# A change to a kernel

A Trainium2 kernel in raw Bass. Each change is traced through the code before it is run; then its result is given, and at the end why.

## The kernel

This version passes the check below. Parts that the changes do not touch are left out, as marked.

~~~python
from contextlib import ExitStack
import concourse.bass as bass
from concourse import mybir
ALU = mybir.AluOpType
ACT = mybir.ActivationFunctionType
F32 = mybir.dt.float32
F32R = mybir.dt.float32r
BF16 = mybir.dt.bfloat16
F8 = mybir.dt.float8e4
AX_X = mybir.AxisListType.X
P = 128
HEADS = 16
# ... lines 13 to 18 left out
def adaln_block(nc, x, wq, bq, wk, bk, wv, bv, wo, bo, wf, bf, cond, wmod, out):
    B, L, D = x.shape
    NT = L // P
    NC = D // P
    DH = D // HEADS
    HC = HEADS // NC
    INV_SCALE = 1.0 / float(DH) ** 0.5
    NB = D // BLOCK
    MODS = wmod.shape[1] // D
    assert P % DH == 0 and L == 512 and D == 256
    OFFS = [0]
    while 2 * max(OFFS[-1], 1) < L or OFFS[-1] == 0:
        OFFS.append(max(1, 2 * OFFS[-1]))
    NO = len(OFFS)
    assert NO == 10
    SLOT = [2 * (n % 4) + n // 4 for n in range(8)] + [8, 10]
# ... lines 35 to 41 stand in the diff
    REST_AT = ORDER.index(REST)
    SETS = [[0, 1, 2, 3], [4, 5, 6, 7], [8, 9]]
    A, BB, RING = 0, 1, 2
    NRING = 4
    MERGE = NO
    ADDS = [1, 2, 3, 4, 5, 6, MERGE, 7, 8, 9]
    INTO_A = [2, 4, 6, 7, 8, 9, MERGE]
    NADD = len(ADDS)
# ... lines 50 to 55 left out
    rows_dram = nc.dram_tensor("mod_rows", [B, NROWS, D], F32, kind="Internal")
    cols_dram = nc.dram_tensor("mod_cols", [B, P, 2 * NC], F32, kind="Internal")
    bias_dram = nc.dram_tensor("gated_biases", [B, NSPLIT, 2, D], BF16, kind="Internal")
    bq_dram = nc.dram_tensor("q_bias_rows", [1, NSPLIT, D], BF16, kind="Internal")
    with ExitStack() as ctx:
        def sb(name, shape, dt=F32):
            return ctx.enter_context(nc.sbuf_tensor(name, shape, dt))
        def sem(name):
# ... lines 64 to 69 stand in the diff
        minus_half = sb("minus_half", [P, NT])
        ones3 = sb("ones3", [NSPLIT, L], BF16)
        w_raw = sb("w_raw", [P, 5, NC, D])
# ... lines 73 to 81 left out
        siluT = sb("siluT", [P, NC, B])
        pv_buf = sb("pv_buf", [P, RING + NRING, NC, L])
        wmod_sb = pv_buf[:, 0:3, :, :].rearrange("p a c l -> p (a c l)").rearrange("p (k n) -> p k n", k=NC)
        mod = pv_buf[0:B, 3:5, :, :].rearrange("p a c l -> p (a c l)")[:, 0:MODS * D].rearrange("b (m n) -> b m n", n=D)
        split8 = sb("split8", [B, NSPLIT, 2, D], BF16)
# ... lines 87 to 89 left out
        cols8 = sb("cols8", [P, B, 2 * NC])
# ... lines 91 to 95 left out
        x_norm = sb("x_norm", [P, NT, D])
        dump = sb("dump", [P, NT, D])
        hT = sb("hT", [P, NC, L])
        kT = sb("kT", [P, 2, NC, L])
        vT = sb("vT", [P, 2, NC, L])
# ... lines 101 to 104 left out
        sum2, negmean2, sq2, var2, rstd2, shift2 = (sb(nm, [P, NT]) for nm in
                                                    ("sum2", "negmean2", "sq2", "var2", "rstd2", "shift2"))
        stats2 = sb("stats2", [P, NT, 6])
# ... lines 108 to 123 stand in the diff
        wf_g = sb("wf_g", [P, NC, D])
        x_res = sb("x_res", [P, NT, D])
        x1 = sb("x1", [P, NX1, NT, D])
# ... lines 127 to 133 left out
        xd = zq[:, :].rearrange("p (t c) -> p t c", c=D)
        xdT = sb("xdT", [P, NC, L])
        outb = sb("outb", [P, NT, D])
        cond_sb, cond_e, cond_r, silu = (h2[0:B, i, :] for i in range(NT))
        brow = zq[0:B, 0:2 * D].rearrange("b (i c) -> b i c", c=D)
        bq_row, bq_rest = (zq[0:1, i * D:i * D + D] for i in (2, 3))
        sgn, mag = outb[0:B, 0:2, :], outb[0:B, 2:4, :]
        gated8, rest8 = (xdT[0:B, i, :].rearrange("b (i c) -> b i c", c=D) for i in range(2))
# ... lines 142 to 151 left out
        s_const = sem("constants_made")
# ... lines 153 to 156 left out
        s_wTe = sem("weights_transposed")
# ... lines 158 to 174 left out
        s_xnorm = sem("x_norm_ready")
        s_hTp = sem("hT_in_psum")
        s_hT = sem("hT_ready")
        s_q = sem("q_in_psum")
        s_kp = sem("k_in_psum")
        s_k = sem("k_ready")
        s_vp = sem("v_in_psum")
        s_v = sem("v_ready")
        s_prod = sem("qk_products_ready")
        s_sp = sem("scores_in_psum")
        s_s = sem("scores_ready")
        s_T = sem("scores_by_token")
        s_sm = sem("softmax_dve_step")
        s_max = sem("max_ready")
        s_em = sem("exp_of_max_ready")
        s_d = sem("scores_less_max")
        s_e = sem("exps_ready")
        s_w = sem("weights_normalised")
        s_hi = sem("weights_high_part")
        s_lo = sem("weights_split")
# ... lines 195 to 198 left out
        s_pv = sem("pv_product_done")
# ... lines 200 to 213 left out
        s_xdT = sem("xdT_ready")
        s_ffp = sem("ffn_in_psum")
# ... lines 216 to 222 stand in the diff
        NPOST = 3
        NSM = 5
        TILE = [(t // 2, (t % 2) * D) for t in range(NT)]
        LAST = B - 1
        STEPS = range(-3, B + 3)
        def has(i):
            return 0 <= i < B
        def upto(i):
            return min(max(i, 0), B)
        def by_token(ps):
            return ps[:, :, :].rearrange("p k (t c) -> p (k t) c", c=D)
        def over(small, n):
            return small.unsqueeze(2).broadcast_to([small.shape[0], small.shape[1], n])
        def ring(n):
            return pv_buf[:, RING + (n - 1) % NRING]
        def adds_before(b, n):
            return NADD * b + ADDS.index(n) + 1
        def last_adds(n):
            return NADD * LAST + LAST_POOL.index(n) + 1
        def modulate(engine, ops, b):
            engine.wait_ge(s_rowm, 16 * b + 16)
            engine.wait_ge(s_x1n, b + 1)
            ops.tensor_tensor(x1_norm[:, :, :], x1_norm[:, :, :], rows_mod[:, 0:1, :].broadcast_to([P, NT, D]),
                              ALU.mult).then_inc(s_mod, 1)
# ... lines 247 to 249 left out
            ops.tensor_tensor(h2[:, :, :], x1_norm[:, :, :], rows_mod[:, 1:2, :].broadcast_to([P, NT, D]),
                              ALU.add).then_inc(s_h2, 1)
        block = ctx.enter_context(nc.Block())
        @block.sync
        def _(sp):
# ... lines 255 to 258 left out
            for i, bias in enumerate((bk, bv)):
                sp.dma_start(bias_rows[NC * i:NC * i + NC, :], bias.rearrange("(c p) -> c p", p=P)).then_inc(s_small, 16)
# ... lines 261 to 274 left out
            sp.dma_start(brow[:, 0, :], bo.partition_broadcast(B)).then_inc(s_brow, 16)
            sp.dma_start(brow[:, 1, :], bf.partition_broadcast(B)).then_inc(s_brow, 16)
            sp.dma_start(x_res[:, :, :], tokens(x[0])).then_inc(s_xres, 16)
            sp.wait_ge(s_bqout, 16)
            sp.dma_start(bias_q[:, :], bq_dram.ap()[0]).then_inc(s_bq, 16)
            def load_x(b):
# ... lines 281 to 287 stand in the diff
                    sp.wait_ge(s_h2, b)
                sp.dma_start(rows_mod[:, :, :], rows_dram.ap()[b, CB:SB + 1].partition_broadcast(P)).then_inc(s_rowm, 16)
# ... lines 290 to 308 left out
            def store(b):
                sp.wait_ge(s_outb, 2 * b + 2)
# ... lines 311 to 350 left out
            sp.wait_ge(s_out, 16 * B)
        @block.gpsimd
        def _(pool):
            nc.gpsimd.memset(ident[:, :], 0.0).then_inc(s_const, 1)
            pool.wait_ge(s_const, 1)
            nc.gpsimd.affine_select(out=ident[:, :], in_=ident[:, :], compare_op=ALU.not_equal, fill=1.0, base=0,
                                    pattern=[[-1, P]], channel_multiplier=1).then_inc(s_const, 1)
            nc.gpsimd.memset(tie[:, :], TIE_DOWN).then_inc(s_const, 1)
            nc.gpsimd.memset(minus_half[:, :], -0.5).then_inc(s_const, 1)
            nc.gpsimd.memset(sel_sum[:, :, :, :], 1.0).then_inc(s_const, 1)
            nc.gpsimd.memset(ones3[:, :], 1.0).then_inc(s_const, 1)
            pool.wait_ge(s_const, 6)
            n = 6
            for half_ in range(2):
                for c in range(NC):
                    base = 16 * half_ + HC * c
                    v = sel_sum[:, half_, c, :]
                    nc.gpsimd.affine_select(out=v, in_=v, compare_op=ALU.is_ge, fill=0.0, base=DH * base,
                                            pattern=[[-DH, 32]], channel_multiplier=1).then_inc(s_const, 1)
                    n += 1
                    pool.wait_ge(s_const, n)
                    nc.gpsimd.affine_select(out=v, in_=v, compare_op=ALU.is_ge, fill=0.0, base=DH - 1 - DH * base,
                                            pattern=[[DH, 32]], channel_multiplier=-1).then_inc(s_const, 1)
                    n += 1
            assert n == CONST_SUM
            nc.gpsimd.memset(sel_bc_f[:, :, :, :], 0.0).then_inc(s_const, 1)
            for part in range(2):
                pool.wait_ge(s_const, CONST_SUM + 1 + part)
                v = sel_bc_f[:, :, :, :].rearrange("p s c (g k) -> p s (c g) k", k=DH)
                nc.gpsimd.affine_select(out=v, in_=v, compare_op=ALU.not_equal, fill=1.0, base=-16 * part,
                                        pattern=[[-32, 4], [-1, HEADS], [0, DH]],
# ... lines 382 to 387 stand in the diff
                pool.wait_ge(s_split, 1)
                nc.gpsimd.tensor_tensor(rest8[:, :, :], gated8[:, :, :], split8[:, 0], ALU.subtract).then_inc(s_split, 1)
# ... lines 390 to 392 left out
                nc.gpsimd.tensor_tensor(rest8[:, :, :], rest8[:, :, :], split8[:, 1], ALU.subtract).then_inc(s_split, 1)
                pool.wait_ge(s_split, 4)
                nc.gpsimd.tensor_copy(split8[:, 2], rest8[:, :, :]).then_inc(s_split, 1)
            def gate_projection(b):
                pool.wait_ge(s_rowga, 16 * b + 16)
                if b == 0:
                    pool.wait_ge(s_wTe, 4)
                else:
                    pool.wait_ge(s_yp, b)
                nc.gpsimd.tensor_tensor(wo_g[:, :, :], wT[:, 3, :, :],
                                        row_ga[:, :, :].broadcast_to([P, NC, D]), ALU.mult).then_inc(s_wog, 1)
            def gate_ffn(b):
                pool.wait_ge(s_rowgb, 16 * b + 16)
                if b == 0:
                    pool.wait_ge(s_wTe, 5)
                else:
                    pool.wait_ge(s_ffp, 2 * b)
                nc.gpsimd.tensor_tensor(wf_g[:, :, :], wT[:, 4, :, :],
                                        row_gb[:, :, :].broadcast_to([P, NC, D]), ALU.mult).then_inc(s_wfg, 1)
            def rstd_before(b):
                pool.wait_ge(s_var1, b + 1)
                if b > 0:
                    pool.wait_ge(s_xnorm, b)
                nc.gpsimd.tensor_tensor(rstd1[:, :], var1[:, :], minus_half[:, :], ALU.pow).then_inc(s_rs1, 1)
                pool.wait_ge(s_rs1, NRS1 * b + 1)
                nc.gpsimd.tensor_tensor(shift1[:, :], negmean1[:, :], rstd1[:, :], ALU.mult).then_inc(s_rs1, 1)
            def rstd_after(b):
# ... lines 420 to 422 left out
                nc.gpsimd.tensor_tensor(shift2[:, :], negmean2[:, :], rstd2[:, :], ALU.mult).then_inc(s_rs2, 1)
            def add(b, n):
                i = ADDS.index(n)
                to_a = n in INTO_A
                o = 0 if n == MERGE else OFFS[n]
                if n != MERGE:
                    pool.wait_ge(s_pv, NO * b + n + 1)
                if to_a:
                    pool.wait_ge(s_acc0, b + 1)
                if i:
                    pool.wait_ge(s_add, NADD * b + i)
                dst = pv_buf[:, A if to_a else BB, :, o:L]
                src = pv_buf[:, BB] if n == MERGE else ring(n)
                nc.gpsimd.tensor_tensor(dst, dst, src[:, :, o:L], ALU.add).then_inc(s_add, 1)
            def add_last(n):
                pool.wait_ge(s_pv, NO * LAST + n + 1)
                if n == LAST_POOL[0]:
                    pool.wait_ge(s_acc0, LAST + 1)
# ... lines 441 to 443 left out
                dst = pv_buf[:, A, :, o:L]
                nc.gpsimd.tensor_tensor(dst, dst, ring(n)[:, :, o:L], ALU.add).then_inc(s_add, 1)
            for b in STEPS:
                if b == 0:
                    split_gated_biases()
                if has(b - 2) and b - 2 != LAST:
                    modulate(pool, nc.gpsimd, b - 2)
                if has(b - 3):
# ... lines 452 to 461 stand in the diff
                    for n in ADDS[3:]:
                        add(b, n)
                if b == LAST:
# ... lines 465 to 467 left out
                if b - 1 == LAST:
                    rstd_after(LAST)
        @block.tensor
        def _(pe):
            pe.wait_ge(s_const, 3)
            pe.wait_ge(s_cset, 3)
            for k in range(NC):
                mm = nc.tensor.transpose(ps23[:, 0, B * k:B * k + B], silu[:, P * k:P * k + P], ident[0:B, 0:B])
            mm.then_inc(s_pset, 1)
            def modulation(dst, j):
                for k in range(NC):
                    mm = nc.tensor.matmul(dst, siluT[:, k, :], wmod_sb[:, k, 512 * j:512 * j + 512],
                                          start=(k == 0), stop=(k == NC - 1))
                return mm
            pe.wait_ge(s_aset, 2)
            pe.wait_ge(s_wmod[0], 16)
            modulation(ps45[0:B, 0, :], 0).then_inc(s_pset, 1)
            pe.wait_ge(s_cset, 5)
            for j in range(2 * NC):
                mm = nc.tensor.transpose(ps23[:, 1, B * j:B * j + B], mod[:, j // NC, P * (j % NC):P * (j % NC) + P],
                                         ident[0:B, 0:B])
            pe.wait_ge(s_small, 32)
            mm = nc.tensor.transpose(ps23[:, 1, 64:64 + 2 * NC], bias_rows[:, :], ident[0:2 * NC, 0:2 * NC])
            mm.then_inc(s_pset, 1)
            def weight_transposes(i):
                if i < 4:
                    pe.wait_ge(s_w_in[i], 16)
                if i == 3:
# ... lines 496 to 503 stand in the diff
                                                 ident[:, :])
                mm.then_inc(s_pset, 1)
            def other_modulation():
                pe.wait_ge(s_wmod[1], 16)
                pe.wait_ge(s_wTe, 2)
                modulation(ps67[0:B, 0, :], 1)
# ... lines 510 to 529 stand in the diff
                    mm = nc.tensor.matmul(ps23[:, j, :], wT[:, 1, k, P * j:P * j + P], hT[:, k, :],
                                          start=(k == 0), stop=(k == NC - 1))
                mm.then_inc(s_kp, 1)
            def q_rows(b):
                if b == 0:
                    pe.wait_ge(s_bq, 16)
                    pe.wait_ge(s_const, 6)
                else:
                    pe.wait_ge(s_prod, NO * b)
                for j in range(NC):
                    nc.tensor.matmul(ps01[:, j, :], bias_q[:, P * j:P * j + P], ones3[:, :], start=True, stop=False)
                    for k in range(NC):
                        mm = nc.tensor.matmul(ps01[:, j, :], wT[:, 0, k, P * j:P * j + P], hT[:, k, :],
                                              start=False, stop=(k == NC - 1))
                mm.then_inc(s_q, 1)
            def v_rows(b, j):
                if b == 0:
                    pe.wait_ge(s_k, NC)
                else:
                    pe.wait_ge(s_wr, CHUNKS * (b - 1) + (3, 2)[j])
                for k in range(NC):
                    mm = nc.tensor.matmul(ps23[:, j, :], wT[:, 2, k, P * j:P * j + P], hT[:, k, :],
                                          start=(k == 0), stop=(k == NC - 1))
                mm.then_inc(s_vp, 1)
# ... lines 554 to 571 stand in the diff
                pe.wait_ge(s_s, 2 * b + 2)
                if b == 0:
                    pe.wait_ge(s_cset, SETUP_MOD)
# ... lines 575 to 590 stand in the diff
                for t in range(NT):
                    mm = nc.tensor.transpose(
                        dst[:, P * t:P * t + P],
                        w_split[:, t, 4 * j:4 * j + 4, :, :].bitcast(F32).rearrange("p s a h -> p (s a h)"),
                        ident[:, :])
                mm.then_inc(s_wrp, 1)
            def broadcast(b, k):
# ... lines 598 to 612 stand in the diff
                    if ORDER[k - 2] == REST:
                        pe.wait_ge(s_acc0, b + 1)
                    else:
                        pe.wait_ge(s_pv, NO * b + ORDER[k - 2] + 1)
                pe.wait_ge(s_wr, CHUNKS * b + s // 4 + 1)
                for c in range(NC):
                    mm = nc.tensor.matmul(ps[:, c, :], sel_bc[:, s % 4, c, :], w_rows[:, s // 4, :],
                                          start=True, stop=True)
                mm.then_inc(s_bc, 1)
            def project(b):
                pe.wait_ge(s_batt, 16 * b + 16)
                if has(b + 1):
                    pe.wait_ge(s_d, b + 2)
                else:
                    pe.wait_ge(s_pv, NO * b + NO - 1)
                for k2 in range(2):
                    nc.tensor.matmul(ps67[:, k2, :].rearrange("p (t c) -> p t c", c=D), ones3[:, 0:P],
                                     bias_att[:, :].unsqueeze(1).broadcast_to([NSPLIT, 2, D]), start=True, stop=False)
                pe.wait_ge(s_wog, b + 1)
                def add_up(part, last):
                    for t in range(NT):
                        k2, col = TILE[t]
                        for k in range(NC):
                            mm = nc.tensor.matmul(ps67[:, k2, col:col + D], pv_buf[:, part, k, P * t:P * t + P],
                                                  wo_g[:, k, :], start=False,
                                                  stop=last and t % 2 == 1 and k == NC - 1)
                    return mm
                if b == LAST:
# ... lines 641 to 643 left out
                    mm = add_up(BB, True)
                else:
                    pe.wait_ge(s_add, NADD * (b + 1))
                    mm = add_up(A, True)
# ... lines 648 to 662 stand in the diff
                        pe.wait_ge(s_outb, 2 * b)
                else:
                    pe.wait_ge(s_outb, 2 * b + 1)
                nc.tensor.matmul(ps23[:, 0, :].rearrange("p (t c) -> p t c", c=D), ones3[:, 0:P],
                                 bias_ffn[:, :].unsqueeze(1).broadcast_to([NSPLIT, 2, D]), start=True, stop=False)
                pe.wait_ge(s_xdT, b + 1)
                pe.wait_ge(s_wfg, b + 1)
                for t in (2 * half_, 2 * half_ + 1):
                    col = TILE[t][1]
                    for k in range(NC):
                        mm = nc.tensor.matmul(ps23[:, 0, col:col + D], xdT[:, k, P * t:P * t + P], wf_g[:, k, :],
                                              start=False, stop=(t % 2 == 1 and k == NC - 1))
                mm.then_inc(s_ffp, 1)
            for b in STEPS:
                main, pre, ahead, post = has(b), has(b + 1), has(b + 2), has(b - 3)
# ... lines 678 to 681 left out
                if post:
# ... lines 683 to 685 left out
                if has(b - 1):
                    project(b - 1)
                if main:
                    weight_rows(b, 0)
                    weight_rows(b, 1)
                    broadcast(b, 0)
                    weight_rows(b, 2)
                    broadcast(b, 1)
                if pre:
                    v_rows(b + 1, 1)
                if main:
                    broadcast(b, 2)
                if pre:
                    v_rows(b + 1, 0)
# ... lines 700 to 731 stand in the diff
                    broadcast(b, 10)
                if pre:
                    scores_by_token(b + 1)
        @block.scalar
        def _(act):
            act.wait_ge(s_cond, 16)
            nc.scalar.activation(cond_e[:, :], cond_sb[:, :], ACT.Exp, scale=-1.0).then_inc(s_aset, 1)
            act.wait_ge(s_pset, 1)
            nc.scalar.activation(siluT[:, :, :], ps23[:, 0, 0:NC * B].rearrange("p (k b) -> p k b", b=B),
# ... lines 741 to 747 stand in the diff
                    ins = nc.scalar.activation(dst[:, t, :], src[:, t, :], ACT.Identity,
                                               scale=rstd[:, t:t + 1], bias=shift[:, t:t + 1])
                ins.then_inc(done, 1)
            def sums_before(b):
                act.wait_ge(s_xin, 16 * b + 16)
                for t in range(NT):
                    ins = nc.scalar.activation(dump[:, t, :], x_in[:, t, :], ACT.Identity, accum_out=sum1[:, t:t + 1])
                ins.then_inc(s_ln1, 1)
            def squares_before(b):
# ... lines 757 to 759 left out
                nc.scalar.activation(negmean1[:, :], sum1[:, :], ACT.Copy, scale=-1.0 / D).then_inc(s_ln1, 1)
                act.wait_ge(s_ln1, NLN1 * b + 2)
                for t in range(NT):
                    ins = nc.scalar.activation(dump[:, t, :], x_in[:, t, :], ACT.Square, bias=negmean1[:, t:t + 1],
                                               accum_out=sq1[:, t:t + 1])
                ins.then_inc(s_ln1, 1)
                act.wait_ge(s_ln1, NLN1 * b + 3)
                nc.scalar.activation(var1[:, :], sq1[:, :], ACT.Copy, scale=1.0 / D, bias=LN_EPS).then_inc(s_var1, 1)
            def norm_before(b):
                act.wait_ge(s_rs1, NRS1 * (b + 1))
                if b > 0:
                    act.wait_ge(s_hTp, b)
                norm(x_in, x_norm, rstd1, shift1, s_xnorm)
            def sums_after(b):
                act.wait_ge(s_x1, b + 1)
                for t in range(NT):
                    ins = nc.scalar.activation(dump[:, t, :], x1[:, b % NX1, t, :], ACT.Identity,
                                               accum_out=sum2[:, t:t + 1])
                ins.then_inc(s_ln2, 1)
            def squares_after(b):
# ... lines 780 to 782 left out
                nc.scalar.activation(negmean2[:, :], sum2[:, :], ACT.Copy, scale=-1.0 / D).then_inc(s_ln2, 1)
                act.wait_ge(s_ln2, NLN2 * b + 2)
                for t in range(NT):
                    ins = nc.scalar.activation(dump[:, t, :], x1[:, b % NX1, t, :], ACT.Square,
                                               bias=negmean2[:, t:t + 1], accum_out=sq2[:, t:t + 1])
                ins.then_inc(s_ln2, 1)
                act.wait_ge(s_ln2, NLN2 * b + 3)
                nc.scalar.activation(var2[:, :], sq2[:, :], ACT.Copy, scale=1.0 / D, bias=LN_EPS).then_inc(s_var2, 1)
            def norm_after(b):
                act.wait_ge(s_rs2, NRS2 * (b + 1))
# ... lines 793 to 812 stand in the diff
                                     bias=bias_cols[:, j:j + 1]).then_inc(s_k, 1)
            def evacuate_v(b):
                if b > 1:
                    act.wait_ge(s_pv, NO * (b - 1))
                    act.wait_ge(s_acc0, b - 1)
                for i, c in enumerate((1, 0)):
                    act.wait_ge(s_vp, NC * b + i + 1)
                    nc.scalar.activation(vT[:, b % 2, c, :], ps23[:, c, :], ACT.Identity,
                                         bias=bias_cols[:, NC + c:NC + c + 1],
                                         accum_out=v_sum[:, b % 2, c:c + 1]).then_inc(s_v, 1)
            def evacuate_xd(b):
                act.wait_ge(s_xdTp, b + 1)
# ... lines 825 to 831 stand in the diff
                act.wait_ge(s_v, 2 * b + 2)
                if b > 0:
                    act.wait_ge(s_yp, b)
                for c in range(NC):
                    ins = nc.scalar.activation(pv_buf[:, A, c, :], ps67[:, c, :], ACT.Copy,
                                               scale=v_sum[:, b % 2, c:c + 1])
                ins.then_inc(s_acc0, 1)
            for b in STEPS:
                main, pre, ahead, norm1 = has(b), has(b + 1), has(b + 2), has(b + 3)
                stats2_here = has(b - 1) and b - 1 != LAST
                if has(b - 3):
                    act.wait_ge(s_const, 3)
# ... lines 844 to 846 left out
                    nc.scalar.activation(q8[:, :], zq[:, :], ACT.Identity, bias=tie[:, 0:1],
                                         saturate=False).then_inc(s_q8, 1)
# ... lines 849 to 856 stand in the diff
                    norm_before(0)
                    for i in range(3):
                        evacuate_weight(i)
                    act.wait_ge(s_const, CONST_BC)
                    nc.scalar.activation(sel_bc[:, :, :, :], sel_bc_f[:, :, :, :], ACT.Copy).then_inc(s_selbc, 1)
                if main and norm1:
                    sums_before(b + 3)
                if has(b - 3):
                    evacuate_xd(b - 3)
                if b == 1:
# ... lines 867 to 873 stand in the diff
                if main and norm1:
                    squares_before(b + 3)
                if pre:
                    evacuate_v(b + 1)
# ... lines 878 to 892 stand in the diff
                    sums_before(b + 3)
                    squares_before(b + 3)
                if norm1 and b > -3:
                    norm_before(b + 3)
                if has(b - 1):
                    norm_after(b - 1)
                if pre:
                    act.wait_ge(s_sp, 2 * (b + 1) + 1)
                    if b >= 0:
# ... lines 902 to 908 stand in the diff
                k = [0]
                def link(ins):
                    k[0] += 1
                    ins.then_inc(s, 1)
                    dve.wait_ge(s, per * b + k[0])
# ... lines 914 to 917 left out
            link(nc.vector.tensor_tensor(bq_rest[:, :], bq_row[:, :], bq_split[:, 0, :], ALU.subtract))
            link(nc.vector.tensor_copy(bq_split[:, 1, :], bq_rest[:, :]))
            link(nc.vector.tensor_tensor(bq_rest[:, :], bq_rest[:, :], bq_split[:, 1, :], ALU.subtract))
# ... lines 921 to 924 left out
            link(nc.vector.tensor_scalar(cond_e[:, :], cond_e[:, :], 1.0, None, ALU.add))
# ... lines 926 to 953 left out
            def setup_ffn_weight():
# ... lines 955 to 957 left out
                dve.wait_ge(s_const, 3)
# ... lines 959 to 969 left out
            def last_variance():
                link, k = chain(s_ln2d, 0, 0)
                dve.wait_ge(s_x1, LAST + 1)
# ... lines 973 to 975 left out
                dve.wait_ge(s_rs2, NRS2 * LAST)
# ... lines 977 to 983 left out
                nc.vector.tensor_tensor(var2[:, :], var2[:, :], diff2[:, :], ALU.add).then_inc(s_var2, 1)
                assert k[0] == NLN2D
            def qk_product(b, n):
                if n == 0:
                    dve.wait_ge(s_q, b + 1)
                    dve.wait_ge(s_k, NC * (b + 1))
# ... lines 990 to 992 left out
                nc.vector.tensor_tensor(prod[:, n, :, o:L], ps01[:, :, o:L], kT[:, b % 2, :, 0:L - o],
                                        ALU.mult).then_inc(s_prod, 1)
            def residual(b):
                dve.wait_ge(s_yp, b + 1)
                dve.wait_ge(s_xres, 16 * b + 16)
                nc.vector.tensor_tensor(x1[:, b % NX1], by_token(ps67), x_res[:, :, :], ALU.add).then_inc(s_x1, 1)
            def block_maxima(b):
# ... lines 1000 to 1005 left out
                nc.vector.reciprocal(mx_inv[:, :], mx_scale[:, :]).then_inc(s_post, 1)
                assert k[0] == NPOST - 1
            def quantise(b):
# ... lines 1009 to 1011 left out
                nc.vector.tensor_tensor(zq[:, :].rearrange("p (g k) -> p g k", k=BLOCK),
                                        h2[:, :, :].rearrange("p t (g k) -> p (t g) k", k=BLOCK),
                                        over(mx_inv[:, :], BLOCK), ALU.mult).then_inc(s_z, 1)
            def dequantise(b):
                dve.wait_ge(s_q8, b + 1)
                nc.vector.tensor_tensor(xd[:, :, :].rearrange("p t (g k) -> p (t g) k", k=BLOCK),
                                        q8[:, :].rearrange("p (g k) -> p g k", k=BLOCK),
                                        over(mx_scale[:, :], BLOCK), ALU.mult).then_inc(s_xd, 1)
            def result(b, half_):
                dve.wait_ge(s_ffp, 2 * b + half_ + 1)
                if b > 0 and half_ == 0:
                    dve.wait_ge(s_out, 16 * b)
# ... lines 1024 to 1067 stand in the diff
                ps = (ps45, ps67)[k % 2]
                dve.wait_ge(s_bc, NORD * b + k + 1)
                if n == 0:
                    dve.wait_ge(s_v, 2 * b + 2)
# ... lines 1072 to 1074 left out
                else:
                    if n == 1 and b > 0:
                        dve.wait_ge(s_add, NADD * b)
                    if n > NRING:
                        if b == LAST:
# ... lines 1080 to 1086 left out
                nc.vector.tensor_tensor(dst[:, :, o:L], ps[:, :, o:L], vT[:, b % 2, :, 0:L - o],
                                        ALU.mult).then_inc(s_pv, 1)
            def add_last(n):
                o = OFFS[n]
                i = LAST_DVE.index(n)
                dve.wait_ge(s_pv, NO * LAST + n + 1)
# ... lines 1093 to 1095 left out
                nc.vector.tensor_tensor(dst, dst, ring(n)[:, :, o:L], ALU.add).then_inc(s_addl, 1)
            for b in STEPS:
                main, pre = has(b), has(b + 1)
                def qk(*ns):
                    if pre:
                        for n in ns:
                            qk_product(b + 1, n)
# ... lines 1103 to 1124 left out
                qk(2)
                pv(1)
                if b - 2 == LAST:
                    modulate(dve, nc.vector, LAST)
                if has(b - 2):
                    block_maxima(b - 2)
                if has(b - 2) and not main:
                    quantise(b - 2)
                pv(2)
                qk(3)
# ... lines 1135 to 1137 left out
                qk(4)
                pv(4)
                qk(5)
# ... lines 1141 to 1155 stand in the diff
                if has(b - 2) and main:
                    quantise(b - 2)
_INS = ["L0_attn_x", "L0_attn_Wq", "L0_attn_bq", "L0_attn_Wk", "L0_attn_bk", "L0_attn_Wv", "L0_attn_bv", "L0_attn_Wo",
# ... lines 1159 to 1173 left out
~~~

## The check

Each version is built for the chip and then run in the instruction-level simulator with its race detector on. The run must end, and the outputs must be finite and agree with the reference within bounds. A version can fail by a data race, a semaphore race, a deadlock, NaN or inf, wrong values, a read of memory that it has not written, or a refusal by the build. The simulator fills memory that was never written with NaN and refuses most reads of bytes that still belong to an earlier tile. The race detector takes semaphore waits and drains, with what follows from them, as order. Queue order serves between TensorE's matmuls and transposes, except in the row-tile case below; on another engine it does not order a compute instruction's write after an earlier compute instruction's read, whatever the distance. It also counts as data races, when nothing orders them, two engines on one PSUM bank and 32-partition quadrant, reads included; two matmuls from different row tiles of one tiling mode into one bank and quadrant; and two Pool instructions in which different Q7 cores both read or both write the same 16 partitions, the cores being counted from each operand's start partition. A wait on an engine's compute instruction covers its earlier compute instructions. Most reads of SBUF or PSUM bytes last written under another tensor's name are refused, padding included.

## Change 1, to the kernel above

~~~diff
--- before.py
+++ after.py
@@ -35,7 +35,7 @@
     NS = 11
     REST = NS
     SLOTS = NS + 1
-    SCOL = 192
+    TCOL = L // 2
     CHUNKS = SLOTS // 4
     ORDER = [0, 1, 2, REST] + list(range(3, NO))
     NORD = len(ORDER)
@@ -64,6 +64,7 @@
             return ctx.enter_context(nc.semaphore(name))
         ps01, ps23, ps45, ps67 = (ctx.enter_context(nc.psum_tensor(f"ps{i}", [P, 2, 512], F32)) for i in range(4))
         ident = sb("ident", [P, P])
+        fold = sb("fold", [P, P // 2])
         sel_sum = sb("sel_sum", [P, 2, NC, 32])
         sel_bc = sb("sel_bc", [P, 4, NC, P], F32R)
         tie = sb("tie", [P, 1])
@@ -108,16 +109,16 @@
         mean2, diff2 = (sb(nm, [P, NT]) for nm in ("mean2", "diff2"))
         prod = sb("prod", [P, NO, NC, L])
         s_sb = sb("s_sb", [P, L])
-        s2_sb = sb("s2_sb", [64, L])
-        mx = sb("mx", [P, NT, HEADS])
+        s2_sb = sb("s2_sb", [P, L])
+        d = sb("d", [P, NT, NS, HEADS])
+        by_t = ps45[:, :, :].rearrange("p k (t c) -> p (k t) c", c=TCOL)
+        w = by_t[:, :, 0:SLOTS * HEADS].rearrange("p t (s h) -> p t s h", h=HEADS)
+        mx, em_ps, z_sum = (by_t[:, :, (SLOTS + i) * HEADS:(SLOTS + i + 1) * HEADS] for i in range(3))
         mx0 = sb("mx0", [P, NT, HEADS])
         em = sb("em", [P, NT, HEADS])
-        d = sb("d", [P, NT, NS, HEADS])
-        e = sb("e", [P, NT, NS, HEADS])
-        w = sb("w", [P, NT, SLOTS, HEADS])
-        z_sum = sb("z_sum", [P, NT, HEADS])
-        z_all = sb("z_all", [P, NT, HEADS])
         z_inv = sb("z_inv", [P, NT, HEADS])
+        scores = ps67[:, :, :].rearrange("p k (t c) -> p (k t) c", c=TCOL)[:, :, 0:NS * HEADS].rearrange(
+            "p t (s h) -> p t s h", h=HEADS)
         w_split = sb("w_split", [P, NT, SLOTS, 2, HEADS], F32R)
         w_rows = sb("w_rows", [P, CHUNKS, L], F32R)
         wo_g = sb("wo_g", [P, NC, D])
@@ -216,7 +217,7 @@
         s_outb = sem("out_ready")
         CONST_SUM = 6 + 4 * NC
         CONST_BC = CONST_SUM + 3
-        CONST_ALL = CONST_BC + NO - 1
+        CONST_ALL = CONST_BC + NO
         SETUP_COLS, SETUP_MOD, SETUP_ROWS, SETUP_WF = 6, 7, 14, 20
         NBQ, NGATED = 5, 5
         NLN1, NRS1, NLN2, NLN2D, NRS2 = 3, 2, 3, 3, 2
@@ -281,7 +282,7 @@
                 sp.wait_ge(s_xnorm, b)
                 sp.dma_start(x_in[:, :, :], tokens(x[b])).then_inc(s_xin, 16)
             def load_cols(b):
-                sp.wait_ge(s_hT, b)
+                sp.wait_ge(s_hT, NC * b)
                 sp.dma_start(cols[:, :], cols_dram.ap()[b]).then_inc(s_cols, 16)
             def load_rows_mod(b):
                 if b > 0:
@@ -382,6 +383,7 @@
                                         channel_multiplier=1).then_inc(s_const, 1)
             for n in range(1, NO):
                 nc.gpsimd.memset(prod[:, n, :, 0:OFFS[n]], 0.0).then_inc(s_const, 1)
+            nc.gpsimd.tensor_tensor(fold[:, :], ident[:, 0:P // 2], ident[:, P // 2:P], ALU.add).then_inc(s_const, 1)
             def split_gated_biases():
                 pool.wait_ge(s_cset, SETUP_ROWS)
                 nc.gpsimd.tensor_copy(split8[:, 0], gated8[:, :, :]).then_inc(s_split, 1)
@@ -452,10 +454,12 @@
                     gate_ffn(b - 3)
                 if has(b):
                     gate_projection(b)
+                if has(b) and b != LAST:
+                    add(b, ADDS[0])
                 if has(b + 3):
                     rstd_before(b + 3)
                 if has(b) and b != LAST:
-                    for n in ADDS[0:3]:
+                    for n in ADDS[1:3]:
                         add(b, n)
                     if has(b - 1):
                         rstd_after(b - 1)
@@ -496,8 +500,7 @@
                     pe.wait_ge(s_wTe, 3)
                 if i == 4:
                     pe.wait_ge(s_cset, SETUP_WF)
-                    pe.wait_ge(s_pv, NO)
-                ps = (ps01, ps67, ps45, ps45, ps45)[i]
+                ps = (ps01, ps67, ps45, ps45, ps23)[i]
                 for k in range(NC):
                     for c in range(NC):
                         mm = nc.tensor.transpose(ps[:, k, P * c:P * c + P], w_raw[:, i, c, P * k:P * k + P],
@@ -510,20 +513,19 @@
                 modulation(ps67[0:B, 1, :], 2).then_inc(s_pset, 1)
             for i in range(3):
                 weight_transposes(i)
-            def h_transposes(b):
-                pe.wait_ge(s_xnorm, b + 1)
+            def h_transposes(b, c):
+                if c == 1:
+                    pe.wait_ge(s_xnorm, b + 1)
                 if b == 0:
                     pe.wait_ge(s_cset, SETUP_COLS)
                 else:
-                    pe.wait_ge(s_v, 2 * b)
+                    pe.wait_ge(s_v, NC * b - c)
                 for t in range(NT):
-                    for c in range(NC):
-                        mm = nc.tensor.transpose(ps23[:, c, P * t:P * t + P], x_norm[:, t, P * c:P * c + P],
-                                                 ident[:, :])
+                    mm = nc.tensor.transpose(ps23[:, c, P * t:P * t + P], x_norm[:, t, P * c:P * c + P], ident[:, :])
                 mm.then_inc(s_hTp, 1)
             def k_rows(b, j):
-                if j == 0:
-                    pe.wait_ge(s_hT, b + 1)
+                if j == 1:
+                    pe.wait_ge(s_hT, NC * (b + 1))
                     if b == 0:
                         pe.wait_ge(s_wTe, 3)
                 for k in range(NC):
@@ -554,18 +556,26 @@
             def head_sums(b, which):
                 pe.wait_ge(s_prod, NO * b + max(SETS[which]) + 1)
                 if which == 0:
-                    pe.wait_ge(s_k, NC * upto(b + 2))
-                    pe.wait_ge(s_v, 2 * (b + 1))
+                    pe.wait_ge(s_k, min(NC * (b + 1) + 1, NC * B))
+                    pe.wait_ge(s_v, NC * b + 1)
                     if b == 0:
                         pe.wait_ge(s_const, CONST_ALL)
-                if which == 2:
-                    pe.wait_ge(s_s, 2 * b + 1)
-                for c in range(NC):
-                    for g, n in enumerate(SETS[which]):
-                        mm = nc.tensor.matmul(ps23[32 * g:32 * g + 32, 1, :], sel_sum[:, which % 2, c, :],
-                                              prod[:, n, c, :],
-                                              start=(c == 0 and which != 1), stop=(c == NC - 1 and which != 0),
-                                              skip_group_check=True)
+                if which < 2:
+                    for c in range(NC):
+                        for g, n in enumerate(SETS[which]):
+                            mm = nc.tensor.matmul(ps23[32 * g:32 * g + 32, 1, :], sel_sum[:, which, c, :],
+                                                  prod[:, n, c, :], start=(c == 0 and which == 0),
+                                                  stop=(c == NC - 1 and which == 1), skip_group_check=True)
+                else:
+                    pe.wait_ge(s_k, NC * upto(b + 2))
+                    pe.wait_ge(s_v, NC * (b + 1))
+                    if b > 2:
+                        pe.wait_ge(s_outb, 2 * (b - 2))
+                    for c in range(NC):
+                        for i, n in enumerate(SETS[which]):
+                            g = 2 * c + i
+                            mm = nc.tensor.matmul(ps23[32 * g:32 * g + 32, 0, :], sel_sum[:, 0, c, :],
+                                                  prod[:, n, c, :], start=True, stop=True, skip_group_check=True)
                 if which:
                     mm.then_inc(s_sp, 1)
             def scores_by_token(b):
@@ -575,16 +585,20 @@
                 else:
                     pe.wait_ge(s_pv, NO * (b - 1) + NO - 1)
                 for t in range(NT):
-                    col = SCOL * (t % 2)
+                    col = TCOL * (t % 2)
                     nc.tensor.transpose(ps67[:, t // 2, col:col + P], s_sb[:, P * t:P * t + P], ident[:, :])
-                    mm = nc.tensor.transpose(ps67[:, t // 2, col + P:col + SCOL], s2_sb[:, P * t:P * t + P],
-                                             ident[0:64, 0:64])
+                for t in range(NT):
+                    col = TCOL * (t % 2) + P
+                    mm = nc.tensor.matmul(ps67[:, t // 2, col:col + P // 2], s2_sb[:, P * t:P * t + P], fold[:, :],
+                                          start=True, stop=True, skip_group_check=True)
                 mm.then_inc(s_T, 1)
             def weight_rows(b, j):
                 if j == 0:
                     pe.wait_ge(s_lo, b + 1)
-                    if b > 3:
-                        pe.wait_ge(s_outb, 2 * (b - 3))
+                    if has(b - 3):
+                        pe.wait_ge(s_xdT, b - 2)
+                    if b == 1:
+                        pe.wait_ge(s_wTe, 5)
                 if j == 2:
                     pe.wait_ge(s_wr, CHUNKS * b + 1)
                 dst = ps23[:, j % 2, :]
@@ -598,15 +612,9 @@
                 s = REST if ORDER[k] == REST else SLOT[ORDER[k]]
                 ps = (ps45, ps67)[k % 2]
                 if k == 0:
+                    pe.wait_ge(s_lo, b + 1)
                     if b == 0:
                         pe.wait_ge(s_selbc, 1)
-                        pe.wait_ge(s_wTe, 4)
-                    else:
-                        pe.wait_ge(s_pv, NO * b)
-                    if b == 1:
-                        pe.wait_ge(s_wTe, 5)
-                    if has(b - 3):
-                        pe.wait_ge(s_xdT, b - 2)
                 if k == 1 and b > 0:
                     pe.wait_ge(s_x1, b)
                 if k >= 2:
@@ -648,15 +656,16 @@
                 mm.then_inc(s_yp, 1)
             def xd_transposes(b):
                 pe.wait_ge(s_xd, b + 1)
-                pe.wait_ge(s_pv, NO * upto(b + 3))
+                if b > 0:
+                    pe.wait_ge(s_outb, 2 * b)
                 for t in range(NT):
                     for c in range(NC):
-                        mm = nc.tensor.transpose(ps45[:, c, P * t:P * t + P], xd[:, t, P * c:P * c + P], ident[:, :])
+                        mm = nc.tensor.transpose(ps23[:, c, P * t:P * t + P], xd[:, t, P * c:P * c + P], ident[:, :])
                 mm.then_inc(s_xdTp, 1)
             def ffn(b, half_):
                 if half_ == 0:
                     pe.wait_ge(s_bffn, 16 * b + 16)
-                    pe.wait_ge(s_k, min(NC * (b + 5) + 1, NC * B))
+                    pe.wait_ge(s_k, NC * upto(b + 6))
                     pe.wait_ge(s_v, 2 * upto(b + 5))
                     pe.wait_ge(s_wr, CHUNKS * upto(b + 4))
                     if b > 0:
@@ -700,32 +709,35 @@
                 if main:
                     broadcast(b, 3)
                 if ahead:
-                    h_transposes(b + 2)
+                    h_transposes(b + 2, 1)
                 if main:
                     broadcast(b, 4)
                 if ahead:
-                    k_rows(b + 2, 0)
+                    h_transposes(b + 2, 0)
                 if main:
                     broadcast(b, 5)
                 if ahead:
                     k_rows(b + 2, 1)
+                if main:
+                    broadcast(b, 6)
+                if ahead:
+                    k_rows(b + 2, 0)
                 if b == -1:
                     weight_transposes(3)
                 if main:
-                    broadcast(b, 6)
                     broadcast(b, 7)
                 if pre:
                     head_sums(b + 1, 0)
+                if post:
+                    ffn(b - 3, 0)
                 if main:
                     broadcast(b, 8)
                 if post:
-                    ffn(b - 3, 0)
+                    ffn(b - 3, 1)
                 if pre:
                     head_sums(b + 1, 1)
                 if main:
                     broadcast(b, 9)
-                if post:
-                    ffn(b - 3, 1)
                 if pre:
                     head_sums(b + 1, 2)
                 if main:
@@ -741,7 +753,7 @@
                                  ACT.Copy).then_inc(s_aset, 1)
             def evacuate_weight(i):
                 act.wait_ge(s_pset, 4 + i + (i >= 3))
-                ps = (ps01, ps67, ps45, ps45, ps45)[i]
+                ps = (ps01, ps67, ps45, ps45, ps23)[i]
                 nc.scalar.activation(wT[:, i, :, :], ps[:, :, 0:D], ACT.Copy).then_inc(s_wTe, 1)
             def norm(src, dst, rstd, shift, done):
                 for t in range(NT):
@@ -793,20 +805,18 @@
                 if b > 0:
                     act.wait_ge(s_h2, b)
                 norm(x1[:, b % NX1], x1_norm, rstd2, shift2, s_x1n)
-            def h_modulated(b):
-                act.wait_ge(s_hTp, b + 1)
+            def h_modulated(b, c):
+                act.wait_ge(s_hTp, NC * (b + 1) - c)
                 if b == 0:
                     act.wait_ge(s_cset, SETUP_COLS)
                     mod_cols = cols8[:, 0, :]
                 else:
                     act.wait_ge(s_cols, 16 * b)
                     mod_cols = cols
-                for c in range(NC):
-                    ins = nc.scalar.activation(hT[:, c, :], ps23[:, c, :], ACT.Identity,
-                                               scale=mod_cols[:, NC + c:NC + c + 1], bias=mod_cols[:, c:c + 1])
-                ins.then_inc(s_hT, 1)
+                nc.scalar.activation(hT[:, c, :], ps23[:, c, :], ACT.Identity, scale=mod_cols[:, NC + c:NC + c + 1],
+                                     bias=mod_cols[:, c:c + 1]).then_inc(s_hT, 1)
             def evacuate_k(b, j):
-                act.wait_ge(s_kp, NC * b + j + 1)
+                act.wait_ge(s_kp, NC * (b + 1) - j)
                 if b > 1:
                     act.wait_ge(s_prod, NO * (b - 1))
                 nc.scalar.activation(kT[:, b % 2, j, :], ps23[:, j, :], ACT.Identity,
@@ -825,7 +835,7 @@
                 if b > 0:
                     act.wait_ge(s_ffp, 2 * b)
                 for c in range(NC):
-                    ins = nc.scalar.activation(xdT[:, c, :], ps45[:, c, :], ACT.Copy)
+                    ins = nc.scalar.activation(xdT[:, c, :], ps23[:, c, :], ACT.Copy)
                 ins.then_inc(s_xdT, 1)
             def start_acc(b):
                 act.wait_ge(s_bc, NORD * b + REST_AT + 1)
@@ -849,8 +859,9 @@
                 if main:
                     act.wait_ge(s_max, b + 1)
                     nc.scalar.activation(em[:, :, :], mx0[:, :, :], ACT.Exp, scale=-INV_SCALE).then_inc(s_em, 1)
+                    nc.scalar.activation(em_ps, mx0[:, :, :], ACT.Exp, scale=-INV_SCALE).then_inc(s_em, 1)
                     act.wait_ge(s_d, b + 1)
-                    nc.scalar.activation(e[:, :, :, :], d[:, :, :, :], ACT.Exp, scale=INV_SCALE).then_inc(s_e, 1)
+                    nc.scalar.activation(w[:, :, 0:NS, :], d[:, :, :, :], ACT.Exp, scale=INV_SCALE).then_inc(s_e, 1)
                 if b == -3:
                     sums_before(0)
                     squares_before(0)
@@ -867,7 +878,7 @@
                     evacuate_weight(4)
                 if main:
                     act.wait_ge(s_w, b + 1)
-                    nc.scalar.activation(w_split[:, :, :, 0, :], w[:, :, :, :], ACT.Copy).then_inc(s_hi, 1)
+                    nc.scalar.activation(w_split[:, :, :, 0, :], w, ACT.Copy).then_inc(s_hi, 1)
                     for j in range(CHUNKS):
                         act.wait_ge(s_wrp, CHUNKS * b + j + 1)
                         nc.scalar.activation(w_rows[:, j, :], ps23[:, j % 2, :], ACT.Copy).then_inc(s_wr, 1)
@@ -878,15 +889,15 @@
                 if main:
                     start_acc(b)
                 if ahead:
-                    h_modulated(b + 2)
+                    h_modulated(b + 2, 1)
+                    h_modulated(b + 2, 0)
                 if stats2_here:
                     sums_after(b - 1)
                 if ahead:
+                    evacuate_k(b + 2, 1)
                     evacuate_k(b + 2, 0)
                 if stats2_here:
                     squares_after(b - 1)
-                if ahead:
-                    evacuate_k(b + 2, 1)
                 if b == -1:
                     evacuate_weight(3)
                 if not main and norm1 and b > -3:
@@ -902,7 +913,7 @@
                         act.wait_ge(s_T, b + 1)
                     nc.scalar.activation(s_sb[:, :], ps23[:, 1, :], ACT.Copy).then_inc(s_s, 1)
                     act.wait_ge(s_sp, 2 * (b + 1) + 2)
-                    nc.scalar.activation(s2_sb[:, :], ps23[0:64, 1, :], ACT.Copy).then_inc(s_s, 1)
+                    nc.scalar.activation(s2_sb[:, :], ps23[:, 0, :], ACT.Copy).then_inc(s_s, 1)
         @block.vector
         def _(dve):
             def chain(s, per, b):
@@ -1024,44 +1035,37 @@
                 t = slice(2 * half_, 2 * half_ + 2)
                 nc.vector.tensor_tensor(outb[:, t, :], ps23[:, 0, :].rearrange("p (t c) -> p t c", c=D),
                                         x1[:, b % NX1, t, :], ALU.add).then_inc(s_outb, 1)
-            def scores_view(k2, order):
-                v = ps67[:, k2, 0:2 * SCOL].rearrange("p (t s h) -> p t s h", t=2, h=HEADS)[:, :, 0:NS, :]
-                return v.rearrange(f"p t s h -> {order}")
             def softmax_max(b):
                 link, k = chain(s_sm, NSM, b)
                 dve.wait_ge(s_T, b + 1)
-                for k2 in range(2):
-                    ins = nc.vector.tensor_reduce(mx[:, 2 * k2:2 * k2 + 2, :], scores_view(k2, "p t h s"), AX_X,
-                                                  ALU.max)
-                link(ins)
-                nc.vector.tensor_scalar(mx0[:, :, :], mx[:, :, :], 0.0, None, ALU.max).then_inc(s_max, 1)
+                if b == 0:
+                    dve.wait_ge(s_wTe, 4)
+                else:
+                    dve.wait_ge(s_pv, NO * b)
+                link(nc.vector.tensor_reduce(mx, scores.rearrange("p t s h -> p t h s"), AX_X, ALU.max))
+                nc.vector.tensor_scalar(mx0[:, :, :], mx, 0.0, None, ALU.max).then_inc(s_max, 1)
                 dve.wait_ge(s_max, b + 1)
-                for k2 in range(2):
-                    ins = nc.vector.tensor_tensor(
-                        d[:, 2 * k2:2 * k2 + 2, :, :], scores_view(k2, "p t s h"),
-                        mx0[:, 2 * k2:2 * k2 + 2, :].unsqueeze(2).broadcast_to([P, 2, NS, HEADS]), ALU.subtract)
-                ins.then_inc(s_d, 1)
+                nc.vector.tensor_tensor(d[:, :, :, :], scores, per_head(mx0, NS), ALU.subtract).then_inc(s_d, 1)
             def per_head(v, n):
                 return v[:, :, :].unsqueeze(2).broadcast_to([P, NT, n, HEADS])
             def softmax_weights(b):
                 link, k = chain(s_sm, NSM, b)
                 k[0] = 1
-                dve.wait_ge(s_em, b + 1)
+                dve.wait_ge(s_em, 2 * b + 2)
                 dve.wait_ge(s_e, b + 1)
-                link(nc.vector.tensor_tensor(w[:, :, 0:NS, :], e[:, :, :, :], per_head(em, NS), ALU.subtract))
-                link(nc.vector.tensor_reduce(z_sum[:, :, :], w[:, :, 0:NS, :].rearrange("p t s h -> p t h s"), AX_X,
-                                             ALU.add))
-                link(nc.vector.scalar_tensor_tensor(out=z_all[:, :, :], in0=em[:, :, :], scalar=float(L),
-                                                    in1=z_sum[:, :, :], op0=ALU.mult, op1=ALU.add))
-                link(nc.vector.reciprocal(z_inv[:, :, :], z_all[:, :, :]))
-                nc.vector.tensor_tensor(w[:, :, REST, :], em[:, :, :], z_inv[:, :, :], ALU.mult)
-                nc.vector.tensor_tensor(w[:, :, 0:NS, :], w[:, :, 0:NS, :], per_head(z_inv, NS),
-                                        ALU.mult).then_inc(s_w, 1)
+                near = w[:, :, 0:NS, :]
+                link(nc.vector.tensor_tensor(near, near, per_head(em, NS), ALU.subtract))
+                link(nc.vector.tensor_reduce(z_sum, near.rearrange("p t s h -> p t h s"), AX_X, ALU.add))
+                link(nc.vector.scalar_tensor_tensor(out=z_sum, in0=em[:, :, :], scalar=float(L), in1=z_sum,
+                                                    op0=ALU.mult, op1=ALU.add))
+                link(nc.vector.reciprocal(z_inv[:, :, :], z_sum))
+                nc.vector.tensor_tensor(w[:, :, REST, :], em_ps, z_inv[:, :, :], ALU.mult)
+                nc.vector.tensor_tensor(near, near, per_head(z_inv, NS), ALU.mult).then_inc(s_w, 1)
                 assert k[0] == NSM
             def softmax_low(b):
                 dve.wait_ge(s_hi, b + 1)
-                nc.vector.tensor_tensor(w_split[:, :, :, 1, :], w[:, :, :, :],
-                                        w_split[:, :, :, 0, :].bitcast(F32), ALU.subtract).then_inc(s_lo, 1)
+                nc.vector.tensor_tensor(w_split[:, :, :, 1, :], w, w_split[:, :, :, 0, :].bitcast(F32),
+                                        ALU.subtract).then_inc(s_lo, 1)
             def pv_product(b, n):
                 o = OFFS[n]
                 k = ORDER.index(n)
@@ -1141,15 +1145,15 @@
                 pv(5)
                 qk(6)
                 pv(6)
-                qk(7)
                 if has(b - 3):
                     result(b - 3, 0)
+                qk(7)
                 qk(8)
                 pv(7)
+                if has(b - 3):
+                    result(b - 3, 1)
                 qk(9)
                 pv(8)
-                if has(b - 3):
-                    result(b - 3, 1)
                 pv(9)
                 if b == LAST:
                     add_last(9)
~~~

### Trace

1. Hunks in order.
- SCOL=192 becomes TCOL=256. New SBUF `fold` [128,64].
- `s2_sb` grows to 128 partitions. `e`, `w`, `mx`, `z_sum`, `z_all` leave SBUF; `w`, `mx`, `em_ps`, `z_sum` become views of ps45; `scores` is a view of ps67.
- CONST_ALL rises by one; `load_cols` waits NC*b; Pool adds `fold`; add(b, ADDS[0]) moves before `rstd_before`.
- weight_transposes(4) moves to ps23, losing `s_pv, NO`.
- h_transposes, h_modulated and k_rows go per half, half 1 first.
- head_sums set 2 goes to ps23 bank 0 in four quadrants; scores_by_token folds them.
- weight_rows, broadcast, xd_transposes, ffn change waits; the PE, Act and DVE orders move.
- Softmax works in PSUM.

2. Sizes. L=512, D=256, NC=2, DH=16, HC=8, NT=4. One ps tensor is 2 banks per partition. `by_t` is [P,4,256]: t=0,1 in bank 0, t=2,3 in bank 1. `w` takes 12*16=192 columns; mx 192..207, em_ps 208..223, z_sum 224..239, all below 256. Scores take 176 columns. Merging "(k t)" is uniform, as k steps 512 = 2*256. SBUF shrinks: `d` stays, and `e` (2816 B), `w` (3072 B) and three 256 B tiles go; `fold` adds 256 B.

3. Constants. NO-1=9 memsets plus fold give CONST_BC+9+1 = CONST_BC+NO. Does fold read a finished ident? ident is written at s_const 2, and `pool.wait_ge(s_const, 6)` stands before. The operands are all SBUF. PE waits CONST_ALL in head_sums(0,0), ahead of the fold matmul. That closes.

4. Score arithmetic. sel_sum[:,0,c] puts the sums of half c into rows HC*c.. of 16, other rows zero; its 32 columns cover bases 16*half + HC*c, so with which=0 only the first 16 columns are nonzero. Old sets 0 and 1 accumulate in quadrant g. Set 2: g=2c+i, so n=8 lies in quadrants 0 and 2, n=9 in 1 and 3. Fold adds rows p and p+64, giving columns 0..63: slot 8 at 128+0..15, slot 9 absent, slot 10 at 128+32..47. SLOT[8]=8, SLOT[9]=10, so slot 9 receives a zero score as before. NS=11 fits. Are the values right with start=True for each? Each quadrant is written once, and `first_mm` clears per bank and quadrant, as the Trainium skill's PSUM page states.

5. Head sums in sets 0 and 1. start holds for c=0 in set 0; the last matmul of set 1 stops. Between sets 0 and 1, PE writes other things to ps23? `ffn(b-3,0)` and `ffn(b-3,1)` go to ps23 bank 0, a different bank. The open group stays in bank 1. Set 2 also uses bank 0, after ffn half 1. It waits `s_outb, 2*(b-2)` for b>2: called with b+1, ffn for batch (b+1)-4; it needs both results of batch b-3 = b'-4, namely 2*(b'-4)+2 = 2*b'-6. The wait asks 2*(b'-2) = 2b'-4.

6. Is that larger value reachable? With loop step b, b'=b+1, the wait is 2*(b-1). Results emitted through step b cover batches up to b-3, so s_outb = 2*(b-2) at the end of step b. The wait asks 2*(b-1), one batch more. Check the numbering: `if post: ffn(b - 3, ...)` where post=has(b-3), and head_sums receives b+1. For step b=3: ffn(0), result(0,0) and result(0,1) in that step, s_outb=2. Then head_sums(4,2): argument b=4>2, waits 2*(4-2)=4. Results of batch 1 belong to step 4.

7. Does an earlier step settle otherwise? head_sums argument 3 (step 2): b>2, waits 2*(3-2)=2, with ffn(0) not issued until step 3 on PE. PE is in order, `if post` at step 2 is has(-1), false. So PE would stall on s_outb 2, whose increments come from `result(0, ...)`, which waits `s_ffp, 1`, raised only by ffn(0,0) on PE behind. Step 2 is therefore a candidate stall, if B exceeds 3.

8. Is B at least 4? B is not printed. The names `cols8`, `split8`, `gated8`, `rest8`, with `cols8 [P, B, ...]`, point to 8. The passing code carried `if b > 3: pe.wait_ge(s_outb, 2 * (b - 3))` and `upto(b + 5)`, which have use only for a larger B. With B=8, has(3) holds at step 2 and head_sums(3,2) is issued.

9. Could any other instruction raise s_outb? The printed increment is in `result`, DVE, gated by `s_ffp, 2*b + half_ + 1`. s_ffp is incremented at the end of `ffn`, called only under `if post:` with b-3. At step 2, post = has(-1) = False. So s_outb = 0 while PE stands at `wait_ge(s_outb, 2)`. The removed wait in weight_rows shows the scale: at step b it asked 2*(b-3), results through step b-1. The new one at step b=b'-1 asks 2*(b-1), one batch beyond even the batch whose ffn precedes it in the same step. PE's queue cannot pass the wait.

10. Does something fail before step 2? ps45 softmax: `mx` is written after `s_pv, NO*b` (or `s_wTe, 4` at b=0), by which time DVE's reads of ps45 are done. start_acc reads ps67 (k=3), so Act has no ps45 reader there. Act writes em_ps after s_max, while DVE computes `d` from ps67 and SBUF: different banks. Act writes `w` after s_d; DVE waits s_em 2b+2 and s_e. `broadcast(b,0)` waits s_lo before overwriting `w`. Ordered.

11. Operand rule: at most one PSUM tensor input on VectorE. `near - em` has em in SBUF; `scalar_tensor_tensor` has em in SBUF and z_sum in PSUM; `em_ps * z_inv` has z_inv in SBUF; softmax_low has w in PSUM and w_split in SBUF. Each has one.

12. Half ordering. h_transposes(b,1) waits s_v 2b-1, the first v evacuation (c=1) of batch b-1; c=0 waits 2b. h_modulated c=1 waits s_hTp 2b+1, c=0 waits 2b+2, matching issue order. k_rows(·,1) waits s_hT 2(b+1) before overwriting bank 1; Act's evacuate_k(1) waits s_kp 2b+1. head_sums 0 needs k half 1 of the next batch: 2(b+1)+1. All consistent.

13. weight_transposes(4) into ps23: its call site in PE's step loop is left out, so its order against neighbours cannot be settled there. `weight_rows` at b==1 waits s_wTe 5 afterwards.

14. Weighing: everything traced before step 2 is ordered. The wait of head_sums(3,2) for s_outb 2 lies ahead of ffn(0,·) on the same PE queue, so the cycle is PE, then DVE result(0,0), then PE. It is certain on every schedule for B of 4 or more. The forecast is a deadlock.

Verdict before the run: it deadlocks (chance of passing: 4 in 100).

### Result

The version deadlocked.

~~~text
DeadlockException: Deadlock detected!
simulate(): machine quiescent with 22 timeline(s) still parked — deadlock:
  Core 0: PE waits for DVE, DVE waits for PE.
  Core 0: PE is stuck at I-1201 (Matmult, kernel.py:577): out_ready (Sem179) is 0 and must be >= 2. DVE I-3148 (TensorTensor, kernel.py:1036) would add 1, but comes 40 instructions after I-3082, where DVE is stuck; 15 more instructions would add to it.
  Core 0: DVE is stuck at I-3082 (EventSemaphore, just before kernel.py:1091): weights_broadcast (Sem160) is 32 and must be >= 33. PE I-1208 (Matmult, kernel.py:627) would add 1, but comes 6 instructions after I-1201, where PE is stuck; 55 more instructions would add to it.
  Core 0: ACT is stuck at I-2426 (Activation, kernel.py:916): scores_in_psum (Sem147) is 7 and must be >= 8. PE I-1204 (Matmult, kernel.py:577) would add 1, but comes 3 instructions after I-1201, where PE is stuck; 8 more instructions would add to it.
  Core 0: PL is stuck at I-420 (EventSemaphore, just before kernel.py:438): pv_product_done 
~~~

## Trying a fix

Steps 5 to 9 found it: `s_outb` 0, awaited 2 at PE I-1201, is `head_sums(3, 2)`. Its `s_sp` target 8 confirms batch 3; the Pool line is cut. The repair must request only results through batch b-4: 2*(b-3), from b=4.

~~~diff
--- before.py
+++ after.py
@@ -570,6 +570,6 @@
                     pe.wait_ge(s_k, NC * upto(b + 2))
                     pe.wait_ge(s_v, NC * (b + 1))
-                    if b > 2:
-                        pe.wait_ge(s_outb, 2 * (b - 2))
+                    if b > 3:
+                        pe.wait_ge(s_outb, 2 * (b - 3))
                     for c in range(NC):
                         for i, n in enumerate(SETS[which]):
~~~

At step 3 `head_sums(4, 2)` now asks for 2. Both `ffn(0, ...)` calls precede it on PE, and DVE places `result(0, 1)` before `qk(9)`, so the cycle is gone and bank 0 is still protected. The other printed `s_outb` counts agree. The run had not reached `xd_transposes` in `ps23`, the stores or the last batch, and parts of those orders are left out; a hidden race there is the main risk. Chance of passing: 82 in 100.

The patched version failed with a data race.

~~~text
PsumBankConflict: PSUM bank conflict (core 0): PE WRITE(ps1) and the earlier Activation READ(ps1) both use PSUM bank 2, partitions 0-31, and nothing orders them: the earlier instruction is Activation instruction #371 and engine PE is only synchronized with Activation instructions through #370. Two engines may not access one 2048-byte PSUM bank within the same 32-partition quadrant at the same time, reads included and whether or not their bytes overlap (here partitions 0-127 on Activation and 0-127 on PE): the bank is one single-ported RAM per partition and the hardware does not arbitrate. On trn2 the NEFF runs to completion and NRT reports TRAINIUM_NC_ERROR_TYPE_PSUM_COLLISION (NRT_EXEC_COMPLETED_WITH_ERR, code 1004), a colliding read can return corrupted data and a colliding Activation or DVE write is mostly dropped; measured for every pairing of a PE write, an Activation read or write and a DVE read or write in one block, clean across quadrants and across banks. Order the two with a semaphore wait, or put them on different banks. (neuron-cc's scheduler fences such pairs, in a pass 
~~~

### A second try, on top of the first

The first fault is gone; the run shows another that it hid. Bank 2 is `ps23[:, 0]`, and the cut message prints neither line. The change moved `xd_transposes` and `evacuate_xd` from `ps45` to `ps23`, but `ffn` issues its bias matmul into `ps23[:, 0, :]` before `pe.wait_ge(s_xdT, b + 1)`. While `main` holds, `weight_rows` waits for that `s_xdT` count first. From step 8 it is not called, so the bias of `ffn(5, 0)` can overtake the Activation copy of `ps23[:, 0]`. That is the likely pair: full-partition accesses, with PE synchronised only to #370, one short of the read. This repair orders the bias after `s_xdT`; `ffn` half 0 is the place because the matmul is there, whichever step calls it.

~~~diff
--- before.py
+++ after.py
@@ -666,4 +666,5 @@
                 if half_ == 0:
                     pe.wait_ge(s_bffn, 16 * b + 16)
+                    pe.wait_ge(s_xdT, b + 1)
                     pe.wait_ge(s_k, NC * upto(b + 6))
                     pe.wait_ge(s_v, 2 * upto(b + 5))
@@ -675,5 +676,4 @@
                 nc.tensor.matmul(ps23[:, 0, :].rearrange("p (t c) -> p t c", c=D), ones3[:, 0:P],
                                  bias_ffn[:, :].unsqueeze(1).broadcast_to([NSPLIT, 2, D]), start=True, stop=False)
-                pe.wait_ge(s_xdT, b + 1)
                 pe.wait_ge(s_wfg, b + 1)
                 for t in (2 * half_, 2 * half_ + 1):
~~~

`s_xdT` rises after both copies, so half 0 starts once banks 0 and 1 of `ps23` are read, and half 1 follows on the same queue. No cycle arises: the copies need `xd_transposes(b)` and, for b above 0, the earlier `ffn`, which cannot depend on this bias. The next `xd_transposes` is covered by `s_outb`. The remaining risk is the last batches, whose `dequantise` and store order is partly left out, and the final values. Chance of passing: 86 in 100.

The patched version passed the check.

The pass confirms that both faults are gone: the first patch ended the deadlock, and the second, adding only the `s_xdT` move, passed, which bears out the pair that try 2 called likely. It proves nothing for a chip, where the patched version was not run. This is a cure. The one overlap given up is that of the bias matmul with `evacuate_xd`. The shared bank forbids it for the copy of `ps23[:, 0]`; the matmul now also waits for the copy of `ps23[:, 1]`, because `s_xdT` rises only after both. The layout of the change stays.

## Why change 1 failed

Two rules decide the case. The first follows from the code and the message: PE cannot pass an unmet wait to its later matmuls, so no increment that the wait needs may rest on work issued behind it on that queue. Before the change the third set had no such wait: it used bank 1 of `ps23`, guarded by `s_s`, while `weight_rows` guarded bank 0 with `2 * (b - 3)`. A chip would hang too: the Trainium skill's page on hangs names unsatisfiable semaphore waits as a cause.

The second rule is that two engines on one PSUM bank and quadrant must be ordered by semaphore waits and drains, or what follows from them; the Trainium skill's PSUM page says that the hardware does not arbitrate and reports a collision. The `s_xdT` wait in `ffn` used to protect only the operand `xdT`, because `evacuate_xd` read `ps45`, another set of banks than the bias wrote. Once the copy reads `ps23`, a wait that covers it has to precede the next matmul into the same bank.

The trace in hindsight. The forecast was right; steps 6, 7 and 9 decided it. Step 8 inferred B, which is not printed; the deadlock message settles it: `s_sp` totals 7 + 1 + 8 = 16, two per batch, so B is 8. DVE stopped earlier than the cycle in step 14 says, at its wait for `broadcast(2, 10)`, before `result(0, 0)`, but that result was equally unreachable. Step 1 lists only changed waits for `xd_transposes` and omits its move to `ps23`, and no later step follows the new banks to `ffn` in the loop steps after the last `weight_rows`; the first try's run showed that race, and the patched version removes it. Step 13 rested on left-out lines, and no run reported a fault there.

To carry over. When a wait on a downstream count is moved to a function called with a shifted batch argument, put the first guarded trip into the loop and check that no increment it asks for depends on work issued behind it on the waiting engine's queue. When a result moves to another bank, check the first write into that bank after each read, in the drain steps of the loop too.
